# A change to a kernel

A Trainium2 kernel in Tile for eight cores. Each change is traced through the code before it is run; then its result is given, and at the end why.

## The inputs

From the reference program:

~~~python
kernel_name = 'mk_conv_attn_hybrid_d2_conv_nchw768_r4_f5f95c'
~~~

The reference program's inputs, by name, type and shape, before any split over the cores:

~~~text
x: bfloat16 [8, 192, 16, 16]
L0_conv_conv_w: bfloat16 [192, 220]
L0_conv_conv_b: bfloat16 [192]
L1_attn_wq: bfloat16 [192, 192]
L1_attn_wk: bfloat16 [192, 192]
L1_attn_wv: bfloat16 [192, 192]
L1_ffn_Wg: bfloat16 [8, 192]
L1_ffn_bg: bfloat16 [8]
L1_ffn_W1: bfloat16 [8, 469, 192]
L1_ffn_W2: bfloat16 [8, 469, 192]
L1_ffn_W3: bfloat16 [8, 192, 469]
~~~

## The kernel

This version passes the check below.

~~~python
import numpy as np
import ml_dtypes
from concourse import mybir
import concourse.bass as bass
BF = mybir.dt.bfloat16
F = mybir.dt.float32
R = mybir.dt.float32r
I32 = mybir.dt.int32
U32 = mybir.dt.uint32
OP = mybir.AluOpType
AF = mybir.ActivationFunctionType
AX = mybir.AxisListType
PE = mybir.EngineType.PE
def input_shard_spec():
    a = ("core_a", "core_b", "hbm")
    return {
        "x": (a, None, None, None),
        "L1_ffn_W1": (a, None, None),
        "L1_ffn_W2": (a, None, None),
        "L1_ffn_W3": (a, None, None),
    }
def _consts():
    p = np.arange(128)
    r, wp = p >> 4, p & 15
    par = (np.arange(32) >> 4)[None, :]
    w = (np.arange(32) & 15)[None, :]
    dy = r[:, None] - 3 - par
    ok = (dy >= -3) & (dy <= 3)
    masks = [(wp[:, None] == w + s * dy) & ok for s in (1, 0, -1)]
    causal = np.where(p[None, :] <= p[:, None], 0.0, -1e30)
    upper = (p[:, None] < p[None, :]).astype(np.float64)
    iota = np.broadcast_to(np.arange(256)[None, :], (128, 256))
    cb = np.concatenate([causal, upper] + masks + [iota], axis=1)
    eall = np.zeros((28, 30, 16))
    for q in range(28):
        eall[q, q + 1, :] = 1.0
    grp = np.zeros((128, 96))
    c = np.arange(96)
    grp[:96] = (c[:, None] // 6 == c[None, :] // 6) / 6.0
    cf = np.concatenate([np.eye(128), grp], axis=1)
    bf = ml_dtypes.bfloat16
    return cb.astype(bf), np.ascontiguousarray(cf.astype(np.float32)), eall.reshape(28, 480).astype(bf)
def kernel(tc, ins, outs):
    nc = tc.nc
    x, out = ins["x"], outs[0]
    V, S, G, T = nc.vector, nc.scalar, nc.gpsimd, nc.tensor
    cbn, cfn, ean = _consts()
    cb_d = nc.inline_tensor(cbn, name="kconst_b")
    cf_d = nc.inline_tensor(cfn, name="kconst_f")
    ea_d = nc.inline_tensor(ean, name="kconst_e")
    G8 = [list(range(8))]
    ET = mybir.EngineType
    with tc.sbuf_pool(name="sb", bufs=1) as sb, tc.psum_pool(name="ps", bufs=7) as ps, tc.psum_pool(name="pw", bufs=1) as psw, \
            tc.manual_schedule(engines={ET.PE, ET.DVE, ET.Activation, ET.Pool, ET.SP}):
        def st(shape, dt, name):
            return sb.tile(shape, dt, name=name)
        def bank(shape, dt, name):
            return ps.tile(shape, dt, tag="bank", name=name)
        W1, W2, W3 = ins["L1_ffn_W1"][0], ins["L1_ffn_W2"][0], ins["L1_ffn_W3"][0]
        xt = st([96, 2, 256], BF, "xt")
        cf = st([128, 224], F, "cf")
        cw = st([96, 2, 220], BF, "cw")
        cb = st([128, 608], BF, "cb")
        eall = st([28, 480], BF, "eall")
        wm = st([67, 2, 7, 192], BF, "wm")
        w3 = st([96, 2, 384], BF, "w3")
        w3z = st([96, 2, 128], BF, "w3z")
        wqkv = st([96, 3, 2, 192], BF, "wqkv")
        cbias = st([96, 2], BF, "cbias")
        wg = st([8, 192], BF, "wg")
        bg = st([128, 8], BF, "bg")
        def load_qkv(eng, i, n):
            eng.dma_start(out=wqkv[:, i], in_=ins[n].rearrange("(k p) e -> p k e", p=96))
        nc.sync.dma_start(out=xt[:], in_=x[0].rearrange("(k p) h w -> p k (h w)", p=96))
        nc.scalar.dma_start(out=cf[:], in_=cf_d[:, :])
        nc.sync.dma_start(out=cw[:], in_=ins["L0_conv_conv_w"].rearrange("(k p) c -> p k c", p=96))
        nc.scalar.dma_start(out=eall[:], in_=ea_d[:, :])
        load_qkv(nc.sync, 0, "L1_attn_wq")
        load_qkv(nc.sync, 1, "L1_attn_wk")
        nc.gpsimd.dma_start(out=wg[:], in_=ins["L1_ffn_Wg"][:, :])
        nc.sync.dma_start(out=wm[:, 0], in_=W1.rearrange("(p k) d -> p k d", p=67))
        load_qkv(nc.sync, 2, "L1_attn_wv")
        nc.gpsimd.dma_start(out=cbias[:], in_=ins["L0_conv_conv_b"].rearrange("(k p) -> p k", p=96))
        nc.sync.dma_start(out=wm[:, 1], in_=W2.rearrange("(p k) d -> p k d", p=67))
        nc.sync.dma_start(out=cb[:], in_=cb_d[:, :])
        nc.sync.dma_start(out=w3[:], in_=W3[:, 0:384].rearrange("(k p) f -> p k f", p=96))
        nc.sync.dma_start(out=w3z[:, :, 43:128], in_=W3[:, 384:469].rearrange("(k p) f -> p k f", p=96))
        nc.gpsimd.dma_start(out=bg[:], in_=ins["L1_ffn_bg"][:].partition_broadcast(128))
        causal, upper = cb[:, 0:128], cb[:, 128:256]
        masks = cb[:, 256:352].rearrange("p (m q) -> p m q", m=3)
        iota = cb[:, 352:608]
        identf, grp = cf[:, 0:128], cf[0:96, 128:224]
        NS = 258
        fv = st([96, 2, 22, 16], BF, "fv")
        fh = st([96, 2, 22, 16], BF, "fh")
        onesb = st([128, 256], BF, "onesb")
        onesr = st([96, 2], R, "onesr")
        one1 = st([96, 96], R, "one1")
        mhalf = st([128, 2], F, "mhalf")
        actw = st([128, 1], F, "actw")
        zst = st([128, 3, NS], BF, "zst")
        hb = st([128, 4, NS], BF, "hb")
        mine = st([128, 2178], BF, "mine")
        V.memset(mhalf[:], -0.5)
        S.activation(out=actw[:], in_=mhalf[:, 0:1], func=AF.Exp)
        V.memset(onesr[:].bitcast(F), 1.0 / 192.0)
        V.memset(onesb[:], 1.0)
        wbank = psw.tile([128, 256], F, name="wbank")
        def warm(n):
            for _ in range(n):
                T.matmul(wbank[:], lhsT=onesb[:, 0:128], rhs=onesb[:], start=True, stop=True)
        warm(13)
        V.memset(one1[:].bitcast(F), 1.0)
        for f_ in (fv, fh):
            V.memset(f_[:, :, 0:3], 0.0)
            V.memset(f_[:, :, 19:22], 0.0)
        V.memset(zst[:, :, 0:1], 0.0)
        V.memset(zst[:, :, NS - 1:NS], 0.0)
        V.memset(zst[64:128, 1], 0.0)
        V.memset(zst[0:64, 2], 0.0)
        V.memset(w3z[:, :, 0:43], 0.0)
        V.memset(hb[:, :, 0:1], 0.0)
        V.memset(hb[:, :, NS - 1:NS], 0.0)
        V.memset(mine[:, 0:1410].rearrange("p (b c) -> p b c", b=3)[:, :, 469:470], 0.0)
        every = st([128, 8, 2178], BF, "every")
        identb = st([128, 128], BF, "identb")
        identr = st([128, 128], R, "identr")
        bst = st([96, 2, 6], F, "bst")
        mv = st([96, 2, 2], F, "mv")
        gt = st([96, 2], F, "gt")
        gq = st([96, 2], F, "gq")
        gv = st([96, 2], F, "gv")
        grs = st([96, 2], F, "grs")
        gnb = st([96, 2], F, "gnb")
        f = st([96, 2, 256], R, "f")
        fsq = st([96, 2, 256], BF, "fsq")
        cct = st([28, 192], BF, "cct")
        cwt = st([96, 2, 192], R, "cwt")
        wgm = st([8, 1], F, "wgm")
        wgc = st([8, 192], F, "wgc")
        wgt = st([96, 2, 8], F, "wgt")
        wgr = st([96, 2, 8], R, "wgr")
        wgl = st([96, 2, 8], R, "wgl")
        wx = st([128, 4, 2, 192], BF, "wx")
        qkt = st([96, 2, 2, 192], R, "qkt")
        qkm = st([96, 2, 2], F, "qkm")
        bt = st([96, 2, 192], R, "bt")
        wvt = st([96, 2, 192], R, "wvt")
        wve = st([96, 2, 200], R, "wve")
        wvc = st([96, 2, 200], R, "wvc")
        cbf = st([96, 2], F, "cbf")
        bgf = st([128, 8], F, "bgf")
        n2 = st([128, 2], F, "n2")
        rn = st([128, 2], R, "rn")
        mt = st([128, 4, 8, 32], BF, "mt")
        sc = float(192.0 ** -0.5)
        def expand(kind):
            pwx = bank([128, 2, 192], F, "pwx")
            for par in range(2):
                s0 = (7 * kind - par + 1) * 16
                T.matmul(pwx[:, par], lhsT=eall[:, s0:s0 + 128], rhs=cct[:], start=True, stop=True)
            S.copy(out=wx[:, kind], in_=pwx[:])
        def wblock(i, parts):
            pw = bank([128, 7, 68], BF, "pw")
            for k in range(7):
                for o0, m, c0, n in parts:
                    T.transpose(out=pw[o0:o0 + n, k, 0:67], in_=wm[:, m, k, c0:c0 + n], identity=identb[:67, :67])
            return lambda eng: eng(out=mine[:, 470 * i:470 * i + 469].rearrange("p (a b) -> p b a", b=7), in_=pw[:, :, 0:67])
        def gram(g_, f_, k):
            for j in range(8):
                T.matmul(
                    g_[:, j], lhsT=f_[:, k, 2 * j:2 * j + 8].rearrange("p a b -> p (a b)"),
                    rhs=f_[:, k, 2 * j + 3:2 * j + 5].rearrange("p a b -> p (a b)"),
                    start=(k == 0 and j == 0), stop=(k == 1), skip_group_check=True,
                )
        def maskmul(m):
            V.tensor_tensor(
                out=mt[:, m], in0=(gV if m < 3 else gH)[:],
                in1=masks[:, m if m < 3 else 1].unsqueeze(1).to_broadcast([128, 8, 32]), op=OP.mult,
            )
        def contract(m):
            for par in range(2):
                for ko in range(2):
                    if m < 3:
                        o = po[:, ko].rearrange("p (j a w) -> p j a w", j=8, a=2)[:, :, par]
                    else:
                        o = po[:, ko].rearrange("p (h j a) -> p j a h", j=8, a=2)[:, :, par]
                    T.matmul(
                        o, lhsT=wx[:, m, par, 96 * ko:96 * ko + 96],
                        rhs=mt[:, m].rearrange("p j (a w) -> p j a w", a=2)[:, :, par],
                        start=False, stop=(m == 3 and par == 1), skip_group_check=True,
                    )
        for k in range(2):
            V.bn_stats(out=bst[:, k], in_=xt[:, k])
        for k in range(2):
            V.bn_aggr(out=mv[:, k], in_=bst[:, k])
        V.tensor_tensor(out=gt[:], in0=mv[:, :, 0], in1=mv[:, :, 0], op=OP.mult)
        V.tensor_copy(out=identb[:], in_=identf)
        G.tensor_copy(out=identr[:], in_=identf)
        pg = bank([96, 2, 2], F, "pg")
        T.matmul(pg[:].rearrange("p a b -> p (a b)"), lhsT=grp, rhs=mv[:].rearrange("p a b -> p (a b)"), start=True, stop=False, skip_group_check=True)
        T.matmul(pg[:, :, 1], lhsT=grp, rhs=gt[:], start=False, stop=True, skip_group_check=True)
        warm(3)
        pcw = bank([96, 2, 192], BF, "pcw")
        pcc = bank([28, 192], BF, "pcc")
        for ko in range(2):
            T.transpose(out=pcc[:, 96 * ko:96 * ko + 96], in_=cw[:, ko, 192:220], identity=identb[:96, :96])
        for kc in range(2):
            for ko in range(2):
                T.transpose(out=pcw[:, kc, 96 * ko:96 * ko + 96], in_=cw[:, ko, 96 * kc:96 * kc + 96], identity=identb[:96, :96])
        S.activation(out=gq[:], in_=pg[:, :, 0], func=AF.Square)
        V.scalar_tensor_tensor(out=gv[:], in0=pg[:, :, 1], scalar=1e-5, in1=gq[:], op0=OP.add, op1=OP.subtract)
        G.tensor_tensor(out=grs[:], in0=gv[:], in1=mhalf[:96], op=OP.pow)
        S.copy(out=cwt[:], in_=pcw[:])
        V.tensor_copy(out=cct[:], in_=pcc[:])
        pqk = bank([96, 2, 2, 192], BF, "pqk")
        for i in range(2):
            for ke in range(2):
                for kd in range(2):
                    T.transpose(out=pqk[:, i, ke, 96 * kd:96 * kd + 96], in_=wqkv[:, i, kd, 96 * ke:96 * ke + 96], identity=identb[:96, :96])
        V.scalar_tensor_tensor(out=gnb[:], in0=pg[:, :, 0], scalar=-1.0, in1=grs[:], op0=OP.mult, op1=OP.mult)
        S.activation(out=fsq[:, 1], in_=xt[:, 1], func=AF.Square, bias=gnb[:, 1:2], scale=grs[:, 1:2])
        V.tensor_scalar(out=f[:, 0], in0=xt[:, 0], scalar1=grs[:, 0:1], scalar2=gnb[:, 0:1], op0=OP.mult, op1=OP.add)
        V.tensor_scalar(out=f[:, 1], in0=xt[:, 1], scalar1=grs[:, 1:2], scalar2=gnb[:, 1:2], op0=OP.mult, op1=OP.add)
        V.tensor_tensor(out=fsq[:, 0], in0=f[:, 0].bitcast(F), in1=f[:, 0].bitcast(F), op=OP.mult)
        expand(0)
        expand(1)
        expand(2)
        warm(2)
        pn2 = bank([128, 2], F, "pn2")
        for k in (1, 0):
            for tt in range(2):
                T.matmul(pn2[:, tt:tt + 1], lhsT=fsq[:, k, 128 * tt:128 * tt + 128], rhs=onesb[:96, 0:1], start=(k == 1 and tt == 0), stop=(k == 0), skip_group_check=True)
        V.reduce_sum(out=wgm[:], in_=wg[:], axis=AX.X)
        V.tensor_scalar(out=n2[:], in0=pn2[:], scalar1=1e-24, scalar2=None, op0=OP.max)
        G.tensor_tensor(out=rn[:], in0=n2[:], in1=mhalf[:], op=OP.pow)
        po = bank([96, 2, 256], F, "po")
        for ko in range(2):
            for k in range(2):
                T.matmul(po[:, ko], lhsT=cwt[:, k, 96 * ko:96 * ko + 96], rhs=f[:, k], start=(ko == 0 and k == 0), stop=False, skip_group_check=True)
        expand(3)
        V.tensor_scalar(out=wgm[:], in0=wgm[:], scalar1=1.0 / 192.0, scalar2=None, op0=OP.mult)
        V.tensor_scalar(out=wgc[:], in0=wg[:], scalar1=wgm[:], scalar2=None, op0=OP.subtract)
        warm(3)
        prn = bank([96, 256], F, "prn")
        for tt in range(2):
            T.matmul(prn[:, 128 * tt:128 * tt + 128], lhsT=rn[:, tt:tt + 1].to_broadcast([128, 96]), rhs=identr[:], start=(tt == 0), stop=(tt == 1), skip_group_check=True)
        for k in range(2):
            V.tensor_tensor(out=fv[:, k, 3:19, :].rearrange("p h w -> p (h w)"), in0=prn[:], in1=f[:, k].bitcast(F), op=OP.mult)
        G.tensor_copy(out=wve[:, :, 0:192], in_=wqkv[:, 2])
        pqs = bank([96, 20], F, "pqs")
        for i in range(2):
            for ke in range(2):
                for kd in range(2):
                    c_ = 2 * i + ke
                    T.matmul(pqs[:, c_:c_ + 1], lhsT=wqkv[:, i, kd, 96 * ke:96 * ke + 96], rhs=onesb[:96, 0:1], start=(c_ + kd == 0), stop=(kd == 1), skip_group_check=True)
        pgt = pqs[:, 4:20].rearrange("p (k e) -> p k e", k=2)
        for k in range(2):
            T.matmul(pgt[:, k], lhsT=wgc[:, 96 * k:96 * k + 96], rhs=identf[:8, :8], start=False, stop=True, skip_group_check=True)
        pvt = bank([96, 2, 192], BF, "pvt")
        for ke in range(2):
            for kd in range(2):
                T.transpose(out=pvt[:, ke, 96 * kd:96 * kd + 96], in_=wqkv[:, 2, kd, 96 * ke:96 * ke + 96], identity=identb[:96, :96])
        S.copy(out=wvt[:], in_=pvt[:])
        for k in range(2):
            S.copy(out=fh[:, k, 3:19, :], in_=fv[:, k, 3:19, :].rearrange("p h w -> p w h"))
        V.tensor_scalar(out=qkm[:].rearrange("p a b -> p (a b)"), in0=pqs[:, 0:4], scalar1=-1.0 / 192.0, scalar2=None, op0=OP.mult)
        for ke in range(2):
            V.tensor_scalar(out=qkt[:, 0, ke], in0=pqk[:, 0, ke], scalar1=qkm[:, 0, ke:ke + 1], scalar2=sc, op0=OP.add, op1=OP.mult)
        V.tensor_copy(out=wgr[:], in_=pgt)
        V.tensor_copy(out=wgt[:], in_=pgt)
        ev0 = wblock(0, [(0, 0, 0, 128)])
        ev0(S.copy)
        gV = bank([128, 8, 32], F, "gV")
        gram(gV, fv, 0)
        gram(gV, fv, 1)
        ev1 = wblock(1, [(0, 1, 0, 128)])
        for ke in range(2):
            S.activation(out=qkt[:, 1, ke], in_=pqk[:, 1, ke], func=AF.Identity, bias=qkm[:, 1, ke:ke + 1])
        maskmul(0)
        maskmul(1)
        maskmul(2)
        gH = bank([128, 8, 32], F, "gH")
        gram(gH, fh, 0)
        gram(gH, fh, 1)
        ev2 = wblock(2, [(0, 0, 128, 64), (64, 1, 128, 64)])
        for ko in range(2):
            T.matmul(po[:, ko], lhsT=identb[:96, :96], rhs=xt[:, ko], start=False, stop=False, skip_group_check=True)
        contract(0)
        maskmul(3)
        ev2(S.copy)
        contract(1)
        contract(2)
        contract(3)
        ev1(V.tensor_copy)
        V.tensor_copy(out=cbf[:], in_=cbias[:])
        pb = bank([96, 2, 192], F, "pb")
        for kd in range(2):
            for ke in range(2):
                T.matmul(pb[:, kd], lhsT=qkt[:, 1, ke, 96 * kd:96 * kd + 96], rhs=qkt[:, 0, ke], start=(ke == 0), stop=(ke == 1))
        pw3 = bank([128, 4, 192], BF, "pw3")
        for ft in range(4):
            for k in range(2):
                T.transpose(out=pw3[:, ft, 96 * k:96 * k + 96], in_=w3z[:, k] if ft == 3 else w3[:, k, 128 * ft:128 * ft + 128], identity=identb[:96, :96])
        x2 = st([96, 2, 256], F, "x2")
        x2r = st([96, 2, 256], R, "x2r")
        x2l = st([96, 2, 256], R, "x2l")
        xsq = st([96, 2, 256], BF, "xsq")
        V.tensor_scalar(out=x2r[:, 0], in0=po[:, 0], scalar1=cbf[:, 0:1], scalar2=None, op0=OP.add)
        S.activation(out=x2r[:, 1], in_=po[:, 1], func=AF.Identity, bias=cbf[:, 1:2])
        V.tensor_tensor(out=xsq[:, 0], in0=x2r[:, 0].bitcast(F), in1=x2r[:, 0].bitcast(F), op=OP.mult)
        S.activation(out=xsq[:, 1], in_=po[:, 1], func=AF.Square, bias=cbf[:, 1:2])
        S.copy(out=bt[:], in_=pb[:])
        S.copy(out=mine[:, 1410:2178], in_=pw3[:].rearrange("p a b -> p (a b)"))
        pvg = bank([96, 2, 8], F, "pvg")
        for kd in range(2):
            for ke in range(2):
                T.matmul(pvg[:, kd], lhsT=wvt[:, ke, 96 * kd:96 * kd + 96], rhs=wgr[:, ke], start=(ke == 0), stop=(ke == 1))
        V.tensor_copy(out=wve[:, :, 192:200], in_=pvg[:])
        V.tensor_tensor(out=wgl[:], in0=wgt[:], in1=wgr[:].bitcast(F), op=OP.subtract)
        pst = bank([128, 3, 2], F, "pst")
        for k in range(2):
            for tt in range(2):
                T.matmul(pst[:, tt], lhsT=x2r[:, k, 128 * tt:128 * tt + 128], rhs=onesr[:], start=(k == 0 and tt == 0), stop=(k == 1), skip_group_check=True)
        for k in range(2):
            for tt in range(2):
                T.matmul(pst[:, 2, tt:tt + 1], lhsT=xsq[:, k, 128 * tt:128 * tt + 128], rhs=onesb[:96, 0:1], start=False, stop=(k == 1), skip_group_check=True)
        py = [bank([96, 256], F, f"py{kd}") for kd in range(2)]
        for kd in (1, 0):
            for k in range(2):
                T.matmul(py[kd][:], lhsT=bt[:, k, 96 * kd:96 * kd + 96], rhs=x2r[:, k], start=(k == 0), stop=(k == 1))
        pvs = bank([96, 200], F, "pvs")
        for k in range(2):
            T.matmul(pvs[:], lhsT=one1[:], rhs=wve[:, k], start=(k == 0), stop=(k == 1))
        with tc.collective(replica_groups=G8, shared_outs=[every[:]], sems=1, stream="w") as cc:
            (recv,) = cc.sems
            cc.remote_dma_broadcast_einops(every[:], mine[:], remote_sem=recv, repeat="R p f -> S p R f")
            cc.wait_inc(recv, 16, acquire=[every[:]])
        msq = st([128, 2], F, "msq")
        va0 = st([128, 2], F, "va0")
        va = st([128, 2], F, "va")
        rst = st([128, 2], F, "rst")
        rstr = st([128, 2], R, "rstr")
        yr = st([96, 2, 256], R, "yr")
        V.tensor_copy(out=msq[:], in_=pst[:, 0:2, 0])
        V.tensor_scalar(out=va0[:], in0=pst[:, 2], scalar1=1.0 / 192.0, scalar2=1e-5, op0=OP.mult, op1=OP.add)
        V.tensor_tensor(out=msq[:], in0=msq[:], in1=msq[:], op=OP.mult)
        V.tensor_tensor(out=va[:], in0=va0[:], in1=msq[:], op=OP.subtract)
        G.tensor_tensor(out=rst[:], in0=va[:], in1=mhalf[:], op=OP.pow)
        S.copy(out=yr[:, 1], in_=py[1][:])
        V.tensor_copy(out=yr[:, 0], in_=py[0][:])
        V.scalar_tensor_tensor(
            out=wvc[:], in0=pvs[:].unsqueeze(1).to_broadcast([96, 2, 200]), scalar=-1.0 / 192.0,
            in1=wve[:].bitcast(F), op0=OP.mult, op1=OP.add,
        )
        V.tensor_copy(out=rstr[:], in_=rst[:])
        for k in range(2):
            S.activation(out=x2[:, k], in_=po[:, k], func=AF.Identity, bias=cbf[:, k:k + 1])
        psc = [bank([128, 256], F, f"psc{tt}") for tt in range(2)]
        prs = bank([128, 256], F, "prs")
        rsb = st([128, 256], F, "rsb")
        vr = st([128, 2, 200], R, "vr")
        def score(tt):
            n = 128 * tt + 128
            T.matmul(psc[tt][:, n - 128:n], lhsT=identb[:], rhs=causal, start=True, stop=False, skip_group_check=True)
            for k in (1, 0):
                T.matmul(psc[tt][:, 0:n], lhsT=x2r[:, k, 128 * tt:128 * tt + 128], rhs=yr[:, k, 0:n], start=False, stop=(k == 0), skip_group_check=True)
        score(0)
        for tt in range(2):
            T.matmul(prs[:, 128 * tt:128 * tt + 128], lhsT=rstr[:, tt:tt + 1].to_broadcast([128, 128]), rhs=identr[:], start=(tt == 0), stop=(tt == 1), skip_group_check=True)
        score(1)
        S.copy(out=rsb[:], in_=prs[:])
        pv = bank([128, 2, 200], F, "pv")
        for ut in range(2):
            for k in range(2):
                T.matmul(pv[:, ut], lhsT=x2r[:, k, 128 * ut:128 * ut + 128], rhs=wvc[:, k], start=(k == 0), stop=(k == 1))
        for k in range(2):
            V.scalar_tensor_tensor(out=x2l[:, k], in0=po[:, k], scalar=cbf[:, k:k + 1], in1=x2r[:, k].bitcast(F), op0=OP.add, op1=OP.subtract)
        mx = st([128, 2], F, "mx")
        nb = st([128, 2], F, "nb")
        lsum = st([128, 2], F, "lsum")
        rl = st([128, 2], F, "rl")
        sd = st([128, 2, 256], F, "sd")
        pr = st([128, 2, 256], R, "pr")
        ptr = st([128, 3, 128], R, "ptr")
        t2 = st([128, 2, 200], F, "t2")
        xtk = st([128, 2, 200], F, "xtk")
        for tt in range(2):
            n = 128 * tt + 128
            V.tensor_tensor_reduce(out=sd[:, tt, 0:n], in0=psc[tt][:, 0:n], in1=rsb[:, 0:n], scale=1.0, scalar=-3.0e38, op0=OP.mult, op1=OP.max, accum_out=mx[:, tt:tt + 1])
            V.scalar_tensor_tensor(out=nb[:, tt:tt + 1], in0=mx[:, tt:tt + 1], scalar=-1.0, in1=rst[:, tt:tt + 1], op0=OP.mult, op1=OP.mult)
            S.activation(out=pr[:, tt, 0:n], in_=sd[:, tt, 0:n], func=AF.Exp, bias=nb[:, tt:tt + 1], scale=rst[:, tt:tt + 1], accum_out=lsum[:, tt:tt + 1])
        for ut in range(2):
            S.activation(out=vr[:, ut], in_=pv[:, ut], func=AF.Copy, scale=rst[:, ut:ut + 1])
        pxt = bank([128, 2, 200], F, "pxt")
        for tt in range(2):
            for k in range(2):
                T.transpose(out=pxt[:, tt, 96 * k:96 * k + 96], in_=x2[:, k, 128 * tt:128 * tt + 128], identity=identf[:96, :96])
            for i, (a_, b_) in enumerate(((x2r, wgr), (x2r, wgl), (x2l, wgr))):
                for k in range(2):
                    T.matmul(pxt[:, tt, 192:200], lhsT=a_[:, k, 128 * tt:128 * tt + 128], rhs=b_[:, k], start=(i + k == 0), stop=(i == 2 and k == 1))
        ppt = [bank([128, 2, 128], R, f"ppt{tt}") for tt in range(2)]
        for tt in range(2):
            for ut in range(tt + 1):
                T.transpose(out=ppt[tt][:, ut], in_=pr[:, tt, 128 * ut:128 * ut + 128], identity=identr[:])
            V.tensor_copy(out=ptr[:, tt:2 * tt + 1], in_=ppt[tt][:, 0:tt + 1])
            V.reciprocal(out=rl[:, tt:tt + 1], in_=lsum[:, tt:tt + 1])
        S.copy(out=xtk[:], in_=pxt[:])
        S.activation(out=actw[:], in_=mhalf[:, 0:1], func=AF.Silu)
        V.tensor_copy(out=bgf[:], in_=bg[:])
        warm(3)
        pat = []
        for tt in range(2):
            p_ = bank([128, 200], F, "pat")
            pat.append(p_)
            for ut in range(tt + 1):
                T.matmul(p_[:], lhsT=ptr[:, tt + ut], rhs=vr[:, ut], start=(ut == 0), stop=(ut == tt))
        bs2 = st([128, 2, 6], F, "bs2")
        mv2 = st([128, 2, 2], F, "mv2")
        ve2 = st([128, 2], F, "ve2")
        r2 = st([128, 2], F, "r2")
        lg = st([128, 2, 8], F, "lg")
        m8 = st([128, 2, 8], F, "m8")
        i8 = st([128, 2, 8], U32, "i8")
        oh = st([128, 2, 8], BF, "oh")
        lt = st([128, 2, 8], BF, "lt")
        t2b = st([128, 2, 192], BF, "t2b")
        zb = st([128, 2, 256], BF, "zb")
        for tt in range(2):
            V.scalar_tensor_tensor(out=t2[:, tt], in0=pat[tt][:], scalar=rl[:, tt:tt + 1], in1=xtk[:, tt], op0=OP.mult, op1=OP.add)
        for tt in range(2):
            V.bn_stats(out=bs2[:, tt], in_=t2[:, tt, 0:192])
        for tt in range(2):
            V.bn_aggr(out=mv2[:, tt], in_=bs2[:, tt])
        V.tensor_scalar(out=ve2[:], in0=mv2[:, :, 1], scalar1=1e-5, scalar2=None, op0=OP.add)
        G.tensor_tensor(out=r2[:], in0=ve2[:], in1=mhalf[:], op=OP.pow)
        G.tensor_copy(out=t2b[:], in_=t2[:, :, 0:192])
        nm2 = st([128, 2], F, "nm2")
        V.scalar_tensor_tensor(out=nm2[:], in0=mv2[:, :, 0], scalar=-1.0, in1=r2[:], op0=OP.mult, op1=OP.mult)
        for tt in range(2):
            V.scalar_tensor_tensor(out=lg[:, tt], in0=t2[:, tt, 192:200], scalar=r2[:, tt:tt + 1], in1=bgf[:], op0=OP.mult, op1=OP.add)
        for tt in range(2):
            V.max(out=m8[:, tt], in_=lg[:, tt])
        for tt in range(2):
            V.max_index(out=i8[:, tt], in_max=m8[:, tt], in_values=lg[:, tt])
        io8 = iota[:, 0:8].unsqueeze(1).to_broadcast([128, 2, 8])
        V.tensor_tensor(out=lt[:], in0=io8, in1=i8[:, :, 0:1].to_broadcast([128, 2, 8]), op=OP.is_gt)
        V.tensor_tensor(out=oh[:], in0=io8, in1=i8[:, :, 0:1].to_broadcast([128, 2, 8]), op=OP.is_equal)
        for tt in range(2):
            S.activation(out=zb[:, tt, 0:192], in_=t2[:, tt, 0:192], func=AF.Identity, bias=nm2[:, tt:tt + 1], scale=r2[:, tt:tt + 1])
            S.activation(out=zb[:, tt, 192:256], in_=t2[:, tt, 128:192], func=AF.Identity, bias=nm2[:, tt:tt + 1], scale=r2[:, tt:tt + 1])
        warm(14)
        pcnt = bank([128, 8], F, "pcnt")
        ppos = bank([128, 2, 8], F, "ppos")
        for q in range(2):
            T.matmul(pcnt[:], lhsT=onesb[:, 0:128], rhs=lt[:, q], start=(q == 0), stop=(q == 1))
        for tt in range(2):
            for q in range(2):
                T.matmul(ppos[:, tt], lhsT=onesb[:, 0:128], rhs=lt[:, q], start=(q == 0), stop=False)
            T.matmul(ppos[:, tt], lhsT=upper, rhs=oh[:, tt], start=False, stop=(tt == 0))
            if tt == 1:
                T.matmul(ppos[:, tt], lhsT=onesb[:, 0:128], rhs=oh[:, 0], start=False, stop=True)
        wid = st([1, 8], I32, "wid")
        V.tensor_scalar(out=wid[:, 0:4], in0=pcnt[0:1, 1:5], scalar1=1.0, scalar2=None, op0=OP.add)
        V.tensor_scalar(out=wid[:, 4:8], in0=pcnt[0:1, 4:8], scalar1=-1.0, scalar2=257.0, op0=OP.mult, op1=OP.add)
        pj = st([128, 2, 8], F, "pj")
        pos = st([128, 2], F, "pos")
        pt = st([128, 2, 256], BF, "pt")
        for tt in range(2):
            V.tensor_tensor_reduce(out=pj[:, tt], in0=ppos[:, tt], in1=oh[:, tt], scale=1.0, scalar=0.0, op0=OP.mult, op1=OP.add, accum_out=pos[:, tt:tt + 1])
        for tt in range(2):
            V.tensor_scalar(out=pt[:, tt], in0=iota, scalar1=pos[:, tt:tt + 1], scalar2=None, op0=OP.is_equal)
        warm(4)
        pz = [bank([128, 256], F, f"pz{b}") for b in range(2)]
        for b in (1, 0):
            for tt in range(2):
                T.matmul(pz[b][:], lhsT=zb[:, tt, 128 * b:128 * b + 128], rhs=pt[:, tt], start=(tt == 0), stop=(tt == 1))
        _, wv_ = nc.values_load_multi_w_load_instructions(
            wid[0:1, 0:8], engines=[PE], min_val=1, max_val=257, skip_runtime_bounds_check_because="token counts of 256 tokens")
        wv_ = list(wv_)
        for e in (0, 4):
            T.move_shape([T.shape_register(e + i) for i in range(4)], [[(1 if e < 4 else -1, wv_[e + i])] for i in range(4)])
        V.tensor_copy(out=zst[0:64, 1, 1:257], in_=pz[1][0:64])
        S.copy(out=zst[:, 0, 1:257], in_=pz[0][:])
        S.copy(out=zst[64:128, 2, 1:257], in_=pz[1][64:128])
        ptt = st([128, 2, 256], BF, "ptt")
        ppt2 = bank([128, 2, 256], BF, "ppt2")
        for sl in range(2):
            for tt in range(2):
                T.transpose(out=ppt2[:, sl, 128 * tt:128 * tt + 128], in_=pt[:, tt, 128 * sl:128 * sl + 128], identity=identb[:])
        V.tensor_copy(out=ptt[:], in_=ppt2[:])
        pout = [bank([96, 256], F, f"pout{k}") for k in range(2)]
        for k in range(2):
            for tt in range(2):
                T.matmul(pout[k][:, 128 * tt:128 * tt + 128], lhsT=t2b[:, tt, 96 * k:96 * k + 96], rhs=identb[:], start=(tt == 0), stop=False, skip_group_check=True)
        def sh(ap_l, e):
            return ap_l.shape_from_register(T.shape_register(e))
        def span(ap, e):
            return sh(ap[:, 0:NS] if e < 4 else ap[:, NS - 1::-1], e)
        passes = (3, 4, 2, 5, 1, 6, 0, 7)
        sg = st([128, 4, NS], F, "sg")
        yb = st([128, 2, 2, 256], BF, "yb")
        def up(ft):
            h1 = bank([128, NS], F, "h1")
            h2 = bank([128, NS], F, "h2")
            for m, h_ in ((0, h1), (1, h2)):
                for e in passes:
                    w0 = every[:, e, 470 * m + ft * 128 - (43 if ft == 3 else 0):][:, 0:128]
                    w1_ = every[:, e, 940 + ft * 128 - (43 if ft == 3 else 0):][:, 0:128]
                    T.matmul(span(h_, e), lhsT=w0, rhs=span(zst[:, 0], e), start=True, stop=False)
                    T.matmul(span(h_, e), lhsT=w1_, rhs=span(zst[:, 1 + m], e), start=False, stop=True)
            S.activation(out=sg[:, ft, 1:257], in_=h1[:, 1:257], func=AF.Silu)
            V.tensor_tensor(out=hb[:, ft, 1:257], in0=h2[:, 1:257], in1=sg[:, ft, 1:257], op=OP.mult)
        def down(half, dt):
            yk = bank([128, NS], F, "yk")
            for e in passes:
                for i, ft in enumerate((2 * half, 2 * half + 1)):
                    w_ = every[:, e, 1410 + 192 * ft + 64 * dt:][:, 0:128]
                    T.matmul(span(yk, e), lhsT=w_, rhs=span(hb[:, ft], e), start=(i == 0), stop=(i == 1))
            if half == 0:
                S.copy(out=yb[:, half, dt], in_=yk[:, 1:257])
            else:
                V.tensor_copy(out=yb[:, half, dt], in_=yk[:, 1:257])
        for ft in range(4):
            up(ft)
        pys = [bank([128, 2, 128], F, f"pys{dt}") for dt in range(2)]
        ys = st([128, 2, 2, 128], BF, "ys")
        ob = st([96, 2, 256], BF, "ob")
        oall = st([96, 2, 8, 256], BF, "oall")
        def turn(dt):
            for sl in range(2):
                for half in range(2):
                    T.matmul(pys[dt][:, sl], lhsT=yb[:, half, dt, 128 * sl:128 * sl + 128], rhs=identb[:], start=(half == 0), stop=(half == 1))
            V.tensor_copy(out=ys[:, dt], in_=pys[dt][:])
        def place(k):
            for sl in range(2):
                T.matmul(pout[k][:], lhsT=ys[:, k, sl, 32 * k:32 * k + 96], rhs=ptt[:, sl], start=False, stop=(sl == 1), skip_group_check=True)
            S.copy(out=ob[:, k], in_=pout[k][:])
        down(0, 0)
        down(1, 0)
        down(0, 1)
        turn(0)
        down(1, 1)
        place(0)
        turn(1)
        place(1)
        for k in range(2):
            with tc.collective(replica_groups=G8, shared_outs=[oall[:, k]], sems=1, stream=f"o{k}") as cc:
                (recv,) = cc.sems
                cc.remote_dma_broadcast_einops(oall[:, k], ob[:, k], remote_sem=recv, repeat="R p f -> S p R f")
                cc.wait_inc(recv, 16, acquire=[oall[:, k]])
        for k in range(2):
            (nc.sync if k == 0 else nc.scalar).dma_start(
                out=out[:, 96 * k:96 * k + 96].rearrange("b p h w -> p b (h w)"), in_=oall[:, k])
~~~

## The check

Each version is built for the chip and then run in the instruction-level simulator with its race detector on. The run must end, and the outputs must be finite and agree with the reference within bounds. A version can fail by a data race, a semaphore race, a deadlock, NaN or inf, wrong values, a read of memory that it has not written, or a refusal by the build. The simulator fills memory that was never written with NaN and refuses most reads of bytes that still belong to an earlier tile. Tile gives a tile its slot at its first write; tiles of one tag take their slots in the order in which the code first writes them, while other ready work may be reordered; a deadlock over slots is found when the kernel is built.

## Change 1, to the kernel above

~~~diff
--- before.py
+++ after.py
@@ -84,6 +84,7 @@
         nc.sync.dma_start(out=wm[:, 1], in_=W2.rearrange("(p k) d -> p k d", p=67))
         nc.sync.dma_start(out=cb[:], in_=cb_d[:, :])
         nc.sync.dma_start(out=w3[:], in_=W3[:, 0:384].rearrange("(k p) f -> p k f", p=96))
+        V.memset(w3z[:, :, 0:43], 0.0)
         nc.sync.dma_start(out=w3z[:, :, 43:128], in_=W3[:, 384:469].rearrange("(k p) f -> p k f", p=96))
         nc.gpsimd.dma_start(out=bg[:], in_=ins["L1_ffn_bg"][:].partition_broadcast(128))
         causal, upper = cb[:, 0:128], cb[:, 128:256]
@@ -94,7 +95,6 @@
         fv = st([96, 2, 22, 16], BF, "fv")
         fh = st([96, 2, 22, 16], BF, "fh")
         onesb = st([128, 256], BF, "onesb")
-        onesr = st([96, 2], R, "onesr")
         one1 = st([96, 96], R, "one1")
         mhalf = st([128, 2], F, "mhalf")
         actw = st([128, 1], F, "actw")
@@ -103,7 +103,6 @@
         mine = st([128, 2178], BF, "mine")
         V.memset(mhalf[:], -0.5)
         S.activation(out=actw[:], in_=mhalf[:, 0:1], func=AF.Exp)
-        V.memset(onesr[:].bitcast(F), 1.0 / 192.0)
         V.memset(onesb[:], 1.0)
         wbank = psw.tile([128, 256], F, name="wbank")
         def warm(n):
@@ -118,7 +117,6 @@
         V.memset(zst[:, :, NS - 1:NS], 0.0)
         V.memset(zst[64:128, 1], 0.0)
         V.memset(zst[0:64, 2], 0.0)
-        V.memset(w3z[:, :, 0:43], 0.0)
         V.memset(hb[:, :, 0:1], 0.0)
         V.memset(hb[:, :, NS - 1:NS], 0.0)
         V.memset(mine[:, 0:1410].rearrange("p (b c) -> p b c", b=3)[:, :, 469:470], 0.0)
@@ -127,7 +125,6 @@
         identr = st([128, 128], R, "identr")
         bst = st([96, 2, 6], F, "bst")
         mv = st([96, 2, 2], F, "mv")
-        gt = st([96, 2], F, "gt")
         gq = st([96, 2], F, "gq")
         gv = st([96, 2], F, "gv")
         grs = st([96, 2], F, "grs")
@@ -139,8 +136,7 @@
         wgm = st([8, 1], F, "wgm")
         wgc = st([8, 192], F, "wgc")
         wgt = st([96, 2, 8], F, "wgt")
-        wgr = st([96, 2, 8], R, "wgr")
-        wgl = st([96, 2, 8], R, "wgl")
+        gx = st([96, 228], R, "gx")
         wx = st([128, 4, 2, 192], BF, "wx")
         qkt = st([96, 2, 2, 192], R, "qkt")
         qkm = st([96, 2, 2], F, "qkm")
@@ -182,24 +178,28 @@
             for par in range(2):
                 for ko in range(2):
                     if m < 3:
-                        o = po[:, ko].rearrange("p (j a w) -> p j a w", j=8, a=2)[:, :, par]
+                        o = po[ko].rearrange("p (j a w) -> p j a w", j=8, a=2)[:, :, par]
                     else:
-                        o = po[:, ko].rearrange("p (h j a) -> p j a h", j=8, a=2)[:, :, par]
+                        o = po[ko].rearrange("p (h j a) -> p j a h", j=8, a=2)[:, :, par]
                     T.matmul(
                         o, lhsT=wx[:, m, par, 96 * ko:96 * ko + 96],
                         rhs=mt[:, m].rearrange("p j (a w) -> p j a w", a=2)[:, :, par],
                         start=False, stop=(m == 3 and par == 1), skip_group_check=True,
                     )
+        V.memset(gx[:, 112:114].bitcast(F), 1.0 / 192.0)
+        V.memset(gx[:, 130:132].bitcast(F), 1.0 / 192.0)
         for k in range(2):
             V.bn_stats(out=bst[:, k], in_=xt[:, k])
         for k in range(2):
             V.bn_aggr(out=mv[:, k], in_=bst[:, k])
-        V.tensor_tensor(out=gt[:], in0=mv[:, :, 0], in1=mv[:, :, 0], op=OP.mult)
+        for k in range(2):
+            V.scalar_tensor_tensor(out=mv[:, k, 1:2], in0=mv[:, k, 0:1], scalar=mv[:, k, 0:1], in1=mv[:, k, 1:2], op0=OP.mult, op1=OP.add)
         V.tensor_copy(out=identb[:], in_=identf)
         G.tensor_copy(out=identr[:], in_=identf)
+        G.tensor_copy(out=gx[:, 0:96], in_=identf[:96, :96])
+        G.tensor_copy(out=gx[:, 132:228], in_=identf[:96, :96])
         pg = bank([96, 2, 2], F, "pg")
-        T.matmul(pg[:].rearrange("p a b -> p (a b)"), lhsT=grp, rhs=mv[:].rearrange("p a b -> p (a b)"), start=True, stop=False, skip_group_check=True)
-        T.matmul(pg[:, :, 1], lhsT=grp, rhs=gt[:], start=False, stop=True, skip_group_check=True)
+        T.matmul(pg[:].rearrange("p a b -> p (a b)"), lhsT=grp, rhs=mv[:].rearrange("p a b -> p (a b)"), start=True, stop=True)
         warm(3)
         pcw = bank([96, 2, 192], BF, "pcw")
         pcc = bank([28, 192], BF, "pcc")
@@ -208,10 +208,12 @@
         for kc in range(2):
             for ko in range(2):
                 T.transpose(out=pcw[:, kc, 96 * ko:96 * ko + 96], in_=cw[:, ko, 96 * kc:96 * kc + 96], identity=identb[:96, :96])
+        V.reduce_sum(out=wgm[:], in_=wg[:], axis=AX.X)
+        V.tensor_scalar(out=wgm[:], in0=wgm[:], scalar1=1.0 / 192.0, scalar2=None, op0=OP.mult)
+        V.tensor_scalar(out=wgc[:], in0=wg[:], scalar1=wgm[:], scalar2=None, op0=OP.subtract)
         S.activation(out=gq[:], in_=pg[:, :, 0], func=AF.Square)
         V.scalar_tensor_tensor(out=gv[:], in0=pg[:, :, 1], scalar=1e-5, in1=gq[:], op0=OP.add, op1=OP.subtract)
         G.tensor_tensor(out=grs[:], in0=gv[:], in1=mhalf[:96], op=OP.pow)
-        S.copy(out=cwt[:], in_=pcw[:])
         V.tensor_copy(out=cct[:], in_=pcc[:])
         pqk = bank([96, 2, 2, 192], BF, "pqk")
         for i in range(2):
@@ -221,33 +223,11 @@
         V.scalar_tensor_tensor(out=gnb[:], in0=pg[:, :, 0], scalar=-1.0, in1=grs[:], op0=OP.mult, op1=OP.mult)
         S.activation(out=fsq[:, 1], in_=xt[:, 1], func=AF.Square, bias=gnb[:, 1:2], scale=grs[:, 1:2])
         V.tensor_scalar(out=f[:, 0], in0=xt[:, 0], scalar1=grs[:, 0:1], scalar2=gnb[:, 0:1], op0=OP.mult, op1=OP.add)
+        V.tensor_tensor(out=fsq[:, 0], in0=f[:, 0].bitcast(F), in1=f[:, 0].bitcast(F), op=OP.mult)
         V.tensor_scalar(out=f[:, 1], in0=xt[:, 1], scalar1=grs[:, 1:2], scalar2=gnb[:, 1:2], op0=OP.mult, op1=OP.add)
-        V.tensor_tensor(out=fsq[:, 0], in0=f[:, 0].bitcast(F), in1=f[:, 0].bitcast(F), op=OP.mult)
+        S.copy(out=cwt[:], in_=pcw[:])
         expand(0)
         expand(1)
-        expand(2)
-        warm(2)
-        pn2 = bank([128, 2], F, "pn2")
-        for k in (1, 0):
-            for tt in range(2):
-                T.matmul(pn2[:, tt:tt + 1], lhsT=fsq[:, k, 128 * tt:128 * tt + 128], rhs=onesb[:96, 0:1], start=(k == 1 and tt == 0), stop=(k == 0), skip_group_check=True)
-        V.reduce_sum(out=wgm[:], in_=wg[:], axis=AX.X)
-        V.tensor_scalar(out=n2[:], in0=pn2[:], scalar1=1e-24, scalar2=None, op0=OP.max)
-        G.tensor_tensor(out=rn[:], in0=n2[:], in1=mhalf[:], op=OP.pow)
-        po = bank([96, 2, 256], F, "po")
-        for ko in range(2):
-            for k in range(2):
-                T.matmul(po[:, ko], lhsT=cwt[:, k, 96 * ko:96 * ko + 96], rhs=f[:, k], start=(ko == 0 and k == 0), stop=False, skip_group_check=True)
-        expand(3)
-        V.tensor_scalar(out=wgm[:], in0=wgm[:], scalar1=1.0 / 192.0, scalar2=None, op0=OP.mult)
-        V.tensor_scalar(out=wgc[:], in0=wg[:], scalar1=wgm[:], scalar2=None, op0=OP.subtract)
-        warm(3)
-        prn = bank([96, 256], F, "prn")
-        for tt in range(2):
-            T.matmul(prn[:, 128 * tt:128 * tt + 128], lhsT=rn[:, tt:tt + 1].to_broadcast([128, 96]), rhs=identr[:], start=(tt == 0), stop=(tt == 1), skip_group_check=True)
-        for k in range(2):
-            V.tensor_tensor(out=fv[:, k, 3:19, :].rearrange("p h w -> p (h w)"), in0=prn[:], in1=f[:, k].bitcast(F), op=OP.mult)
-        G.tensor_copy(out=wve[:, :, 0:192], in_=wqkv[:, 2])
         pqs = bank([96, 20], F, "pqs")
         for i in range(2):
             for ke in range(2):
@@ -257,81 +237,101 @@
         pgt = pqs[:, 4:20].rearrange("p (k e) -> p k e", k=2)
         for k in range(2):
             T.matmul(pgt[:, k], lhsT=wgc[:, 96 * k:96 * k + 96], rhs=identf[:8, :8], start=False, stop=True, skip_group_check=True)
+        pn2 = bank([128, 2], F, "pn2")
+        for k in (1, 0):
+            for tt in range(2):
+                T.matmul(pn2[:, tt:tt + 1], lhsT=fsq[:, k, 128 * tt:128 * tt + 128], rhs=onesb[:96, 0:1], start=(k == 1 and tt == 0), stop=(k == 0), skip_group_check=True)
+        V.tensor_scalar(out=n2[:], in0=pn2[:], scalar1=1e-24, scalar2=None, op0=OP.max)
+        G.tensor_tensor(out=rn[:], in0=n2[:], in1=mhalf[:], op=OP.pow)
+        expand(2)
+        po = [bank([96, 256], F, f"po{ko}") for ko in range(2)]
+        for ko in range(2):
+            for k in range(2):
+                T.matmul(po[ko][:], lhsT=cwt[:, k, 96 * ko:96 * ko + 96], rhs=f[:, k], start=(k == 0), stop=False, skip_group_check=True)
+        V.tensor_scalar(out=qkm[:].rearrange("p a b -> p (a b)"), in0=pqs[:, 0:4], scalar1=-1.0 / 192.0, scalar2=None, op0=OP.mult)
+        for ke in range(2):
+            V.tensor_scalar(out=qkt[:, 0, ke], in0=pqk[:, 0, ke], scalar1=qkm[:, 0, ke:ke + 1], scalar2=sc, op0=OP.add, op1=OP.mult)
+        for ke in range(2):
+            S.activation(out=qkt[:, 1, ke], in_=pqk[:, 1, ke], func=AF.Identity, bias=qkm[:, 1, ke:ke + 1])
+        gg = gx[:, 96:132].rearrange("p (k c) -> p k c", k=2)
+        wgr = gg[:, :, 0:8]
+        V.tensor_copy(out=wgr, in_=pgt)
+        V.tensor_copy(out=wgt[:], in_=pgt)
+        warm(4)
+        prn = bank([96, 256], F, "prn")
+        for tt in range(2):
+            T.matmul(prn[:, 128 * tt:128 * tt + 128], lhsT=rn[:, tt:tt + 1].to_broadcast([128, 96]), rhs=identr[:], start=(tt == 0), stop=(tt == 1), skip_group_check=True)
+        for k in range(2):
+            V.tensor_tensor(out=fv[:, k, 3:19, :].rearrange("p h w -> p (h w)"), in0=prn[:], in1=f[:, k].bitcast(F), op=OP.mult)
+        G.tensor_copy(out=wve[:, :, 0:192], in_=wqkv[:, 2])
+        for k in range(2):
+            S.copy(out=fh[:, k, 3:19, :], in_=fv[:, k, 3:19, :].rearrange("p h w -> p w h"))
+        ev0 = wblock(0, [(0, 0, 0, 128)])
+        gV = bank([128, 8, 32], F, "gV")
+        gram(gV, fv, 0)
+        gram(gV, fv, 1)
+        maskmul(0)
+        maskmul(1)
+        maskmul(2)
+        expand(3)
+        ev0(S.copy)
+        pb = bank([96, 2, 192], F, "pb")
+        for kd in range(2):
+            for ke in range(2):
+                T.matmul(pb[:, kd], lhsT=qkt[:, 1, ke, 96 * kd:96 * kd + 96], rhs=qkt[:, 0, ke], start=(ke == 0), stop=(ke == 1))
+        gH = bank([128, 8, 32], F, "gH")
+        gram(gH, fh, 0)
+        gram(gH, fh, 1)
+        S.copy(out=bt[:], in_=pb[:])
+        ev1 = wblock(1, [(0, 1, 0, 128)])
+        ev1(S.copy)
+        for ko in range(2):
+            T.matmul(po[ko][:], lhsT=identb[:96, :96], rhs=xt[:, ko], start=False, stop=False, skip_group_check=True)
+        contract(0)
+        maskmul(3)
+        V.tensor_copy(out=cbf[:], in_=cbias[:])
+        contract(1)
+        ev2 = wblock(2, [(0, 0, 128, 64), (64, 1, 128, 64)])
+        contract(2)
+        contract(3)
         pvt = bank([96, 2, 192], BF, "pvt")
         for ke in range(2):
             for kd in range(2):
                 T.transpose(out=pvt[:, ke, 96 * kd:96 * kd + 96], in_=wqkv[:, 2, kd, 96 * ke:96 * ke + 96], identity=identb[:96, :96])
-        S.copy(out=wvt[:], in_=pvt[:])
-        for k in range(2):
-            S.copy(out=fh[:, k, 3:19, :], in_=fv[:, k, 3:19, :].rearrange("p h w -> p w h"))
-        V.tensor_scalar(out=qkm[:].rearrange("p a b -> p (a b)"), in0=pqs[:, 0:4], scalar1=-1.0 / 192.0, scalar2=None, op0=OP.mult)
-        for ke in range(2):
-            V.tensor_scalar(out=qkt[:, 0, ke], in0=pqk[:, 0, ke], scalar1=qkm[:, 0, ke:ke + 1], scalar2=sc, op0=OP.add, op1=OP.mult)
-        V.tensor_copy(out=wgr[:], in_=pgt)
-        V.tensor_copy(out=wgt[:], in_=pgt)
-        ev0 = wblock(0, [(0, 0, 0, 128)])
-        ev0(S.copy)
-        gV = bank([128, 8, 32], F, "gV")
-        gram(gV, fv, 0)
-        gram(gV, fv, 1)
-        ev1 = wblock(1, [(0, 1, 0, 128)])
-        for ke in range(2):
-            S.activation(out=qkt[:, 1, ke], in_=pqk[:, 1, ke], func=AF.Identity, bias=qkm[:, 1, ke:ke + 1])
-        maskmul(0)
-        maskmul(1)
-        maskmul(2)
-        gH = bank([128, 8, 32], F, "gH")
-        gram(gH, fh, 0)
-        gram(gH, fh, 1)
-        ev2 = wblock(2, [(0, 0, 128, 64), (64, 1, 128, 64)])
-        for ko in range(2):
-            T.matmul(po[:, ko], lhsT=identb[:96, :96], rhs=xt[:, ko], start=False, stop=False, skip_group_check=True)
-        contract(0)
-        maskmul(3)
-        ev2(S.copy)
-        contract(1)
-        contract(2)
-        contract(3)
-        ev1(V.tensor_copy)
-        V.tensor_copy(out=cbf[:], in_=cbias[:])
-        pb = bank([96, 2, 192], F, "pb")
-        for kd in range(2):
-            for ke in range(2):
-                T.matmul(pb[:, kd], lhsT=qkt[:, 1, ke, 96 * kd:96 * kd + 96], rhs=qkt[:, 0, ke], start=(ke == 0), stop=(ke == 1))
         pw3 = bank([128, 4, 192], BF, "pw3")
         for ft in range(4):
             for k in range(2):
                 T.transpose(out=pw3[:, ft, 96 * k:96 * k + 96], in_=w3z[:, k] if ft == 3 else w3[:, k, 128 * ft:128 * ft + 128], identity=identb[:96, :96])
-        x2 = st([96, 2, 256], F, "x2")
         x2r = st([96, 2, 256], R, "x2r")
         x2l = st([96, 2, 256], R, "x2l")
         xsq = st([96, 2, 256], BF, "xsq")
-        V.tensor_scalar(out=x2r[:, 0], in0=po[:, 0], scalar1=cbf[:, 0:1], scalar2=None, op0=OP.add)
-        S.activation(out=x2r[:, 1], in_=po[:, 1], func=AF.Identity, bias=cbf[:, 1:2])
+        V.tensor_scalar(out=x2r[:, 0], in0=po[0][:], scalar1=cbf[:, 0:1], scalar2=None, op0=OP.add)
+        S.activation(out=x2r[:, 1], in_=po[1][:], func=AF.Identity, bias=cbf[:, 1:2])
         V.tensor_tensor(out=xsq[:, 0], in0=x2r[:, 0].bitcast(F), in1=x2r[:, 0].bitcast(F), op=OP.mult)
-        S.activation(out=xsq[:, 1], in_=po[:, 1], func=AF.Square, bias=cbf[:, 1:2])
-        S.copy(out=bt[:], in_=pb[:])
+        S.activation(out=xsq[:, 1], in_=x2r[:, 1].bitcast(F), func=AF.Square)
+        ev2(S.copy)
         S.copy(out=mine[:, 1410:2178], in_=pw3[:].rearrange("p a b -> p (a b)"))
-        pvg = bank([96, 2, 8], F, "pvg")
-        for kd in range(2):
-            for ke in range(2):
-                T.matmul(pvg[:, kd], lhsT=wvt[:, ke, 96 * kd:96 * kd + 96], rhs=wgr[:, ke], start=(ke == 0), stop=(ke == 1))
-        V.tensor_copy(out=wve[:, :, 192:200], in_=pvg[:])
-        V.tensor_tensor(out=wgl[:], in0=wgt[:], in1=wgr[:].bitcast(F), op=OP.subtract)
-        pst = bank([128, 3, 2], F, "pst")
+        V.tensor_copy(out=wvt[:], in_=pvt[:])
+        V.tensor_tensor(out=gg[:, :, 8:16], in0=wgt[:], in1=wgr.bitcast(F), op=OP.subtract)
+        pxt = bank([128, 2, 228], F, "pxt")
+        def tokens(src, first):
+            for k in range(2):
+                for tt in range(2):
+                    T.matmul(pxt[:, tt, 96 * k:96 * k + 114], lhsT=src[:, k, 128 * tt:128 * tt + 128], rhs=gx[:, 114 * k:114 * k + 114], start=(first and k == 0 and tt == 0), stop=not first, skip_group_check=True)
+        warm(4)
+        tokens(x2r, True)
+        psq = bank([128, 2], F, "psq")
         for k in range(2):
             for tt in range(2):
-                T.matmul(pst[:, tt], lhsT=x2r[:, k, 128 * tt:128 * tt + 128], rhs=onesr[:], start=(k == 0 and tt == 0), stop=(k == 1), skip_group_check=True)
-        for k in range(2):
-            for tt in range(2):
-                T.matmul(pst[:, 2, tt:tt + 1], lhsT=xsq[:, k, 128 * tt:128 * tt + 128], rhs=onesb[:96, 0:1], start=False, stop=(k == 1), skip_group_check=True)
+                T.matmul(psq[:, tt:tt + 1], lhsT=xsq[:, k, 128 * tt:128 * tt + 128], rhs=onesb[:96, 0:1], start=(k == 0 and tt == 0), stop=(k == 1), skip_group_check=True)
         py = [bank([96, 256], F, f"py{kd}") for kd in range(2)]
         for kd in (1, 0):
             for k in range(2):
                 T.matmul(py[kd][:], lhsT=bt[:, k, 96 * kd:96 * kd + 96], rhs=x2r[:, k], start=(k == 0), stop=(k == 1))
-        pvs = bank([96, 200], F, "pvs")
-        for k in range(2):
-            T.matmul(pvs[:], lhsT=one1[:], rhs=wve[:, k], start=(k == 0), stop=(k == 1))
+        pvg = bank([96, 2, 8], F, "pvg")
+        for kd in range(2):
+            for ke in range(2):
+                T.matmul(pvg[:, kd], lhsT=wvt[:, ke, 96 * kd:96 * kd + 96], rhs=gg[:, ke, 0:8], start=(ke == 0), stop=(ke == 1))
         with tc.collective(replica_groups=G8, shared_outs=[every[:]], sems=1, stream="w") as cc:
             (recv,) = cc.sems
             cc.remote_dma_broadcast_einops(every[:], mine[:], remote_sem=recv, repeat="R p f -> S p R f")
@@ -342,20 +342,22 @@
         rst = st([128, 2], F, "rst")
         rstr = st([128, 2], R, "rstr")
         yr = st([96, 2, 256], R, "yr")
-        V.tensor_copy(out=msq[:], in_=pst[:, 0:2, 0])
-        V.tensor_scalar(out=va0[:], in0=pst[:, 2], scalar1=1.0 / 192.0, scalar2=1e-5, op0=OP.mult, op1=OP.add)
+        V.tensor_copy(out=msq[:], in_=pxt[:, :, 112])
+        V.tensor_scalar(out=va0[:], in0=psq[:], scalar1=1.0 / 192.0, scalar2=1e-5, op0=OP.mult, op1=OP.add)
         V.tensor_tensor(out=msq[:], in0=msq[:], in1=msq[:], op=OP.mult)
         V.tensor_tensor(out=va[:], in0=va0[:], in1=msq[:], op=OP.subtract)
         G.tensor_tensor(out=rst[:], in0=va[:], in1=mhalf[:], op=OP.pow)
         S.copy(out=yr[:, 1], in_=py[1][:])
         V.tensor_copy(out=yr[:, 0], in_=py[0][:])
+        V.tensor_copy(out=wve[:, :, 192:200], in_=pvg[:])
+        pvs = bank([96, 200], F, "pvs")
+        V.tensor_copy(out=rstr[:], in_=rst[:])
+        for k in range(2):
+            V.scalar_tensor_tensor(out=x2l[:, k], in0=po[k][:], scalar=cbf[:, k:k + 1], in1=x2r[:, k].bitcast(F), op0=OP.add, op1=OP.subtract)
         V.scalar_tensor_tensor(
             out=wvc[:], in0=pvs[:].unsqueeze(1).to_broadcast([96, 2, 200]), scalar=-1.0 / 192.0,
             in1=wve[:].bitcast(F), op0=OP.mult, op1=OP.add,
         )
-        V.tensor_copy(out=rstr[:], in_=rst[:])
-        for k in range(2):
-            S.activation(out=x2[:, k], in_=po[:, k], func=AF.Identity, bias=cbf[:, k:k + 1])
         psc = [bank([128, 256], F, f"psc{tt}") for tt in range(2)]
         prs = bank([128, 256], F, "prs")
         rsb = st([128, 256], F, "rsb")
@@ -366,16 +368,17 @@
             for k in (1, 0):
                 T.matmul(psc[tt][:, 0:n], lhsT=x2r[:, k, 128 * tt:128 * tt + 128], rhs=yr[:, k, 0:n], start=False, stop=(k == 0), skip_group_check=True)
         score(0)
+        score(1)
+        for k in range(2):
+            T.matmul(pvs[:], lhsT=one1[:], rhs=wve[:, k], start=(k == 0), stop=(k == 1))
         for tt in range(2):
             T.matmul(prs[:, 128 * tt:128 * tt + 128], lhsT=rstr[:, tt:tt + 1].to_broadcast([128, 128]), rhs=identr[:], start=(tt == 0), stop=(tt == 1), skip_group_check=True)
-        score(1)
         S.copy(out=rsb[:], in_=prs[:])
+        tokens(x2l, False)
         pv = bank([128, 2, 200], F, "pv")
         for ut in range(2):
             for k in range(2):
                 T.matmul(pv[:, ut], lhsT=x2r[:, k, 128 * ut:128 * ut + 128], rhs=wvc[:, k], start=(k == 0), stop=(k == 1))
-        for k in range(2):
-            V.scalar_tensor_tensor(out=x2l[:, k], in0=po[:, k], scalar=cbf[:, k:k + 1], in1=x2r[:, k].bitcast(F), op0=OP.add, op1=OP.subtract)
         mx = st([128, 2], F, "mx")
         nb = st([128, 2], F, "nb")
         lsum = st([128, 2], F, "lsum")
@@ -392,20 +395,16 @@
             S.activation(out=pr[:, tt, 0:n], in_=sd[:, tt, 0:n], func=AF.Exp, bias=nb[:, tt:tt + 1], scale=rst[:, tt:tt + 1], accum_out=lsum[:, tt:tt + 1])
         for ut in range(2):
             S.activation(out=vr[:, ut], in_=pv[:, ut], func=AF.Copy, scale=rst[:, ut:ut + 1])
-        pxt = bank([128, 2, 200], F, "pxt")
-        for tt in range(2):
-            for k in range(2):
-                T.transpose(out=pxt[:, tt, 96 * k:96 * k + 96], in_=x2[:, k, 128 * tt:128 * tt + 128], identity=identf[:96, :96])
-            for i, (a_, b_) in enumerate(((x2r, wgr), (x2r, wgl), (x2l, wgr))):
-                for k in range(2):
-                    T.matmul(pxt[:, tt, 192:200], lhsT=a_[:, k, 128 * tt:128 * tt + 128], rhs=b_[:, k], start=(i + k == 0), stop=(i == 2 and k == 1))
+        warm(6)
         ppt = [bank([128, 2, 128], R, f"ppt{tt}") for tt in range(2)]
         for tt in range(2):
             for ut in range(tt + 1):
                 T.transpose(out=ppt[tt][:, ut], in_=pr[:, tt, 128 * ut:128 * ut + 128], identity=identr[:])
             V.tensor_copy(out=ptr[:, tt:2 * tt + 1], in_=ppt[tt][:, 0:tt + 1])
             V.reciprocal(out=rl[:, tt:tt + 1], in_=lsum[:, tt:tt + 1])
-        S.copy(out=xtk[:], in_=pxt[:])
+        S.copy(out=xtk[:, :, 0:192].rearrange("p t (k c) -> p t k c", k=2), in_=pxt[:].rearrange("p t (k c) -> p t k c", k=2)[:, :, :, 0:96])
+        V.tensor_copy(out=xtk[:, :, 192:200], in_=pxt[:, :, 96:104])
+        V.tensor_tensor(out=xtk[:, :, 192:200], in0=pxt[:, :, 104:112], in1=xtk[:, :, 192:200], op=OP.add)
         S.activation(out=actw[:], in_=mhalf[:, 0:1], func=AF.Silu)
         V.tensor_copy(out=bgf[:], in_=bg[:])
         warm(3)
~~~

### Trace

1. The diff in order.
- The `w3z[:, :, 0:43]` memset moves ahead of the DMA into columns 43:128.
- `onesr`, `gt`, `wgr`, `wgl` and `x2` go. `gx` [96, 228] R arrives, and `po` becomes two banks.
- The group-norm E[x²] is formed in place in `mv`, and `pg` becomes one matmul.
- `wgm`/`wgc`, `cwt`, `fsq`, `pqs`, `pn2`, `qkt` and `expand(2)`/`expand(3)` are reordered.
- `wblock`, `gram`, `pb` and `pvt` are reordered, and `xsq[:, 1]` reads `x2r`.
- `pst` becomes `pxt` [128, 2, 228] plus `psq` [128, 2]. The transposes of `x2` become `tokens`.
- `pvg` moves later. The `pvs` tile() call moves below the collective, and its matmuls move behind `score(1)`.
- `xtk` is assembled from `pxt` in three pieces, and some `warm` calls change.

2. `w3z`: columns 0:43 and 43:128 are disjoint, and the transposes for `ft == 3` come after both writes. This closes.

3. In-place `mv`: `mv[:, k, 1:2]` becomes mean·mean + var, with `mv[:, k, 0:1]` both as a stream and as a [P, 1] scalar. `pg[:, :, 1]` is then the group average of var + mean², the sum the two old matmuls built. `gv` subtracts `gq`, the squared group mean, so the value is unchanged.

4. `gx` layout. Columns 0:96 hold the identity, 96:132 are `gg`, with two blocks of 18, and 132:228 hold the identity. Block 0 has `wgr` at 96:104, the low part at 104:112 and ones/192 at 112:114. Block 1 has 114:122, 122:130 and 130:132. The two memsets cover 112:114 and 130:132, `G.tensor_copy` fills both identities from SBUF `identf`, and VectorE fills `gg` at 0:8 and 8:16. All 228 columns are written before `tokens`.

5. `tokens`: k=0 writes PSUM columns 0:114 using `gx[:, 0:114]`, and k=1 writes 96:210 using `gx[:, 114:228]`. Columns 96:114 therefore sum both halves of gate and mean. The k=1 identity lands at 114:210. The read view `(k c)` with c=114 takes 0:96 and 114:210, which matches. The tile is 2·228·4 = 1824 bytes, inside one bank.
Do the flags lose data? Only the k=0, tt=0 matmul has start. The Trainium skill page on PSUM says a start clears the written-bits of the whole 2 KiB bank and that later matmuls overwrite where a bit is clear and add where it is set. The tt=1 columns 228 to 455 are first overwritten, and the shared 18 columns are then added. `tokens(x2l, False)` adds on top. `msq` reads column 112 before that addition in code order, so it holds the mean from `x2r`.

6. `po` as two banks: each has its own start at k == 0. The identity and `contract` matmuls use start=False, so the sums add up. The stop comes at m == 3, par == 1, before `x2r`.

7. Slots of tag "bank", 7 of them. Early order: pg, pcw, pcc, pqk, pwx, pwx, pqs, pn2, pwx, po0, po1, prn. When `po1` is first written the earlier `pg`, `pcw`, `pcc` and the first `pwx` have readers already queued on S and V, none waiting for later tiles.
In the middle, po0, po1, gH, pw (ev1), pw (ev2), pvt and pw3 make seven. `gH` is released by `maskmul(3)` and the `ev1` bank by S, both queued ahead of any dependence on `pxt`.
After that, `pxt`, `psq`, `py1`, `py0` and `pvg` need slots from those two, the `ev2` bank, `pw3` and `pvt`. Their readers on S and V wait only for earlier TensorE work. No cycle appears here.

8. `gg[:, :, 8:16]` is subtracted from `wgt` and `wgr`, both written after `pgt`. `wvt` now comes from a VectorE copy of `pvt` before `pvg` reads it. `pvg` reads `gg[:, ke, 0:8]`, written long before. `wve[:, :, 0:192]` is written by GpSimd and 192:200 by `V.tensor_copy(out=wve[:, :, 192:200], in_=pvg[:])`. These close.

9. `pvs`: who writes it before its first read? The old lines put `T.matmul(pvs[:], lhsT=one1[:], rhs=wve[:, k], ...)` before the collective, and they are removed there. In the new order the lines are `pvs = bank([96, 200], F, "pvs")`, then `rstr`, then two `x2l` instructions, then `V.scalar_tensor_tensor(out=wvc[:], in0=pvs[:].unsqueeze(1)...)`. The `psc` tiles, `score(0)` and `score(1)` follow, and only then `T.matmul(pvs[:], lhsT=one1[:], rhs=wve[:, k], start=(k == 0), stop=(k == 1))`.

10. Might the scheduler move the matmul ahead of that read? Dependencies are recorded in the order the instructions are traced. When `wvc` is traced, `pvs` has no writer, so no read-after-write edge exists. When the matmul is traced, the earlier reader gives only a write-after-read edge, which holds the matmul behind the reader. The block also runs under `tc.manual_schedule` with DVE and PE among its engines.
Might another tile named `pvs` supply the bytes? The name is bound once, to a new tile of tag "bank". That tile gets its slot at its first write, which is the late matmul. The reader thus has no bytes of its own: either the bank still belongs to an earlier tile such as `psq` or `py`, or the tile has no contents at all.

11. Consequence: `wvc` feeds `pv`, then `vr`, then the attention result, so the read is not idle. It occurs on every schedule and every core.

12. Remaining places. `xtk` columns 192:200 are copied from 96:104, then 104:112 is added, with one PSUM input in that instruction. `xsq[:, 1]` squares `x2r` after ScalarE wrote it. `warm` writes only its own pool. No further fault is found.

13. Weighing: the layout of `gx` and `pxt`, the split of `po` and the slot order hold. The read of `pvs` ahead of its only writer is certain. The forecast is a refused read of unwritten memory; a build that instead stalls over a tile read before it has a slot is the less likely form of the same fault.

Verdict before the run: it reads memory that it has not written, or goes out of bounds (chance of passing: 3 in 100).

### Result

The version read memory that it had not written, or went out of bounds.

~~~text
concourse.bass_interp.WorkerFailure: Worker process crashed during simulation: 7 (exit code 1)
Worker 7 raised RuntimeError: Attempt to read data for psum tensor pvs_471 (id: 28) accessed memory that's potentially conflicting with
- py0_441 (line 58, id: 25)
~~~

## Trying a fix

Step 9 found this fault. The message's reader of `pvs_471` (id 28) is `wvc`, placed ahead of both `pvs` matmuls; `py0_441` (id 25, line 58) is the earlier bank tile whose bytes it meets. The repair moves `wvc` behind those matmuls, keeping their new place after `score(1)`.

~~~diff
--- before.py
+++ after.py
@@ -355,8 +355,4 @@
         for k in range(2):
             V.scalar_tensor_tensor(out=x2l[:, k], in0=po[k][:], scalar=cbf[:, k:k + 1], in1=x2r[:, k].bitcast(F), op0=OP.add, op1=OP.subtract)
-        V.scalar_tensor_tensor(
-            out=wvc[:], in0=pvs[:].unsqueeze(1).to_broadcast([96, 2, 200]), scalar=-1.0 / 192.0,
-            in1=wve[:].bitcast(F), op0=OP.mult, op1=OP.add,
-        )
         psc = [bank([128, 256], F, f"psc{tt}") for tt in range(2)]
         prs = bank([128, 256], F, "prs")
@@ -372,4 +368,8 @@
         for k in range(2):
             T.matmul(pvs[:], lhsT=one1[:], rhs=wve[:, k], start=(k == 0), stop=(k == 1))
+        V.scalar_tensor_tensor(
+            out=wvc[:], in0=pvs[:].unsqueeze(1).to_broadcast([96, 2, 200]), scalar=-1.0 / 192.0,
+            in1=wve[:].bitcast(F), op0=OP.mult, op1=OP.add,
+        )
         for tt in range(2):
             T.matmul(prs[:, 128 * tt:128 * tt + 128], lhsT=rstr[:, tt:tt + 1].to_broadcast([128, 128]), rhs=identr[:], start=(tt == 0), stop=(tt == 1), skip_group_check=True)
~~~

`wvc` now reads `pvs` after both matmuls and still precedes `pv`. The matmuls need `wve`, `one1` and `yr`, all written by earlier work, and `x2l` stands ahead of `wvc` on VectorE, so no queue cycle appears. With `pv`, live banks are `pxt`, both `psc`, `pvs`, `prs` and `pv`: six of seven. The remaining risk is a later fault in the new `pxt` sums or values that the stopped run hid. Chance of passing: 88 in 100.

The patched version passed the check.

The run confirms that with `wvc` behind both `pvs` matmuls the refused read is gone and nothing behind it fails: the order, the slots and the new `pxt` sums pass the check. It says nothing of a chip, on which the patched version was not run. The patch cures the fault: the same instruction now reads the finished sum, with no order beyond what that read needs. It gives up no part of the change, and the printed code shows no other such read to mend. Two details before the run were wrong: the `pvs` matmuls read only `one1` and `wve`, while `yr` is read by the `score` matmuls ahead of them. The first write of `pv` also waits for `wvc`, the last reader of `pvs`, so at most five of the six named banks are still in use then.

## Why change 1 failed

Tile orders accesses as the code writes them, and a tile() call writes nothing; a matmul traced later can only be held behind the read. In the first kernel the `pvs` matmuls stood before the collective and the read after it, so that order protected the read.

A chip would be harmed too: by the code's order nothing has put the sum into that bank, so `wvc`, `pv` and `vr` would take other data, such as `py`'s (not run).

The trace in hindsight. Step 9 decided it, with step 10 on the missing edge and the borrowed bank. False is step 7's early order, "pg, pcw, pcc, pqk, pwx, pwx, pqs, pn2, pwx, po0, po1, prn": `pcc` is transposed before `pcw`, so it is written first. Step 5 also says too much of "columns 228 to 455": the tt=1 matmuls write only 228 to 437, and nothing reads the rest. Step 7's finding of no slot cycle stands: the failing version was built and ran into the simulator, and the patched version keeps the same tiles and passes. Step 13's doubt between a refused read and a stalled build is settled for the read.

To carry over. When a change moves a tile's writes down or its reads up past other work, look for every reader of that tile left above the write it needs; a tile() call kept above the reader gives it no contents.
